# A change to a kernel

A Trainium2 kernel in Tile. Each change is traced through the code before it is run; then its result is given, and at the end why.

## The reference

~~~python
import numpy as np
import jax
import jax.numpy as jnp
def _softmax(x, axis=-1):
    return jax.nn.softmax(x, axis=axis)
def _gelu(x):
    return jax.nn.gelu(x, approximate=True)
def _silu(x):
    return jax.nn.silu(x)
def _sigmoid(x):
    return jax.nn.sigmoid(x)
def _layernorm(x, axis=-1, eps=1e-05):
    m = jnp.mean(x, axis=axis, keepdims=True)
    v = jnp.var(x, axis=axis, keepdims=True)
    return (x - m) / jnp.sqrt(v + eps)
def _scatter_add(tgt, idx, src, axis=0):
    return tgt.at[idx].add(src)
def _segment_sum(src, seg, n):
    return jax.ops.segment_sum(src, seg, n)
kernel_name = 'mk_seq_postln_d1_jaxref_r4_8a79c0'
def setup_inputs(seed: int=0):
    np.random.seed(seed)
    _w = jnp.asarray
    def _L0_attn_setup():
        import jax, jax.numpy as jnp
        import numpy as np
        from functools import partial
        B_, L_, H_, DIN_, K_, N_, R_ = (2, 512, 256, 512, 4, 16, 64)
        def _selective_scan(x, delta, A, Bm, Cm, D):
            dA = jnp.exp(jnp.einsum('bld,dn->bldn', delta, A))
            dBx = jnp.einsum('bld,bln->bldn', delta * x, Bm)
            b, l, d, n = dA.shape
            def step(z, inp):
                dA_t, dBx_t, c_t = inp
                z = dA_t * z + dBx_t
                y = jnp.einsum('bdn,bn->bd', z, c_t)
                return (z, y)
            z0 = jnp.zeros((b, d, n), x.dtype)
            _, ys = jax.lax.scan(step, z0, (jnp.moveaxis(dA, 1, 0), jnp.moveaxis(dBx, 1, 0), jnp.moveaxis(Cm, 1, 0)))
            y = jnp.moveaxis(ys, 0, 1)
            return y + x * D
        key = jax.random.key(seed)
        ks = jax.random.split(key, 9)
        s = lambda f: 1.0 / f ** 0.5
        A = jnp.tile(jnp.arange(1, N_ + 1, dtype=jnp.float32)[None, :], (DIN_, 1))
        return {'hidden_states': jax.random.normal(ks[0], (B_, L_, H_), jnp.float32), 'w_in': jax.random.normal(ks[1], (2 * DIN_, H_), jnp.float32) * s(H_), 'w_conv': jax.random.normal(ks[2], (DIN_, 1, K_), jnp.float32) * s(DIN_), 'w_xproj': jax.random.normal(ks[3], (R_ + 2 * N_, DIN_), jnp.float32) * s(DIN_), 'w_dt': jax.random.normal(ks[4], (DIN_, R_), jnp.float32) * s(R_), 'b_dt': jnp.zeros((DIN_,), jnp.float32), 'A_log': jnp.log(A), 'D': jnp.ones((DIN_,), jnp.float32), 'w_out': jax.random.normal(ks[5], (H_, DIN_), jnp.float32) * s(DIN_)}
    _L0_attn_in = _L0_attn_setup()
    def _L0_ffn_setup():
        import jax, jax.numpy as jnp
        import numpy as np
        NUM_HEADS = 16
        TOP_K = 2
        key = jax.random.key(seed)
        ks = jax.random.split(key, 5)
        B, S, D, E = (4, 512, 256, 8)
        scale = 0.02
        return {'x': jax.random.normal(ks[0], (B, S, D), dtype=jnp.float32), 'W_qkv': jax.random.normal(ks[1], (D, 3 * D), dtype=jnp.float32) * scale, 'b_qkv': jnp.zeros((3 * D,), dtype=jnp.float32), 'W_gate': jax.random.normal(ks[2], (D, E), dtype=jnp.float32) * scale, 'b_gate': jnp.zeros((E,), dtype=jnp.float32), 'W_experts': jax.random.normal(ks[3], (E, D, D), dtype=jnp.float32) * scale, 'b_experts': jnp.zeros((E, D), dtype=jnp.float32)}
    _L0_ffn_in = _L0_ffn_setup()
    _d = {'L0_attn_hidden_states': _L0_attn_in['hidden_states'], 'L0_attn_w_in': _L0_attn_in['w_in'], 'L0_attn_w_conv': _L0_attn_in['w_conv'], 'L0_attn_w_xproj': _L0_attn_in['w_xproj'], 'L0_attn_w_dt': _L0_attn_in['w_dt'], 'L0_attn_b_dt': _L0_attn_in['b_dt'], 'L0_attn_A_log': _L0_attn_in['A_log'], 'L0_attn_D': _L0_attn_in['D'], 'L0_attn_w_out': _L0_attn_in['w_out'], 'L0_ffn_W_qkv': _L0_ffn_in['W_qkv'], 'L0_ffn_b_qkv': _L0_ffn_in['b_qkv'], 'L0_ffn_W_gate': _L0_ffn_in['W_gate'], 'L0_ffn_b_gate': _L0_ffn_in['b_gate'], 'L0_ffn_W_experts': _L0_ffn_in['W_experts'], 'L0_ffn_b_experts': _L0_ffn_in['b_experts']}
    _x0 = _d['L0_attn_hidden_states']
    _d['L0_attn_hidden_states'] = jax.random.normal(jax.random.fold_in(jax.random.key(seed), 1), (8, 1024, 256), dtype=_x0.dtype)
    del _x0
    return _d
def reference(L0_attn_hidden_states, L0_attn_w_in, L0_attn_w_conv, L0_attn_w_xproj, L0_attn_w_dt, L0_attn_b_dt, L0_attn_A_log, L0_attn_D, L0_attn_w_out, L0_ffn_W_qkv, L0_ffn_b_qkv, L0_ffn_W_gate, L0_ffn_b_gate, L0_ffn_W_experts, L0_ffn_b_experts):
    def _L0_attn_ref(hidden_states, w_in, w_conv, w_xproj, w_dt, b_dt, A_log, D, w_out):
        import jax, jax.numpy as jnp
        import numpy as np
        from functools import partial
        B_, L_, H_, DIN_, K_, N_, R_ = (2, 512, 256, 512, 4, 16, 64)
        def _selective_scan(x, delta, A, Bm, Cm, D):
            dA = jnp.exp(jnp.einsum('bld,dn->bldn', delta, A))
            dBx = jnp.einsum('bld,bln->bldn', delta * x, Bm)
            b, l, d, n = dA.shape
            def step(z, inp):
                dA_t, dBx_t, c_t = inp
                z = dA_t * z + dBx_t
                y = jnp.einsum('bdn,bn->bd', z, c_t)
                return (z, y)
            z0 = jnp.zeros((b, d, n), x.dtype)
            _, ys = jax.lax.scan(step, z0, (jnp.moveaxis(dA, 1, 0), jnp.moveaxis(dBx, 1, 0), jnp.moveaxis(Cm, 1, 0)))
            y = jnp.moveaxis(ys, 0, 1)
            return y + x * D
        b, l, h = hidden_states.shape
        d_in, n = A_log.shape
        hs_res = hidden_states @ w_in.T
        hs, res = (hs_res[..., :d_in], hs_res[..., d_in:])
        xc = jnp.moveaxis(hs, 1, 2)
        xc = jax.lax.conv_general_dilated(xc, w_conv, window_strides=(1,), padding=[(K_ - 1, 0)], dimension_numbers=('NCH', 'OIH', 'NCH'), feature_group_count=d_in)
        hs = jax.nn.silu(jnp.moveaxis(xc, 1, 2))
        A = -jnp.exp(A_log)
        x_dbl = hs @ w_xproj.T
        dt, Bm, Cm = (x_dbl[..., :R_], x_dbl[..., R_:R_ + n], x_dbl[..., R_ + n:])
        delta = jax.nn.softplus(dt @ w_dt.T + b_dt)
        y = _selective_scan(hs, delta, A, Bm, Cm, D)
        y = y * jax.nn.silu(res)
        return y @ w_out.T
    def _L0_ffn_ref(x, W_qkv, b_qkv, W_gate, b_gate, W_experts, b_experts):
        import jax, jax.numpy as jnp
        import numpy as np
        NUM_HEADS = 16
        TOP_K = 2
        B, S, D = x.shape
        H = NUM_HEADS
        hd = D // H
        E = W_gate.shape[-1]
        qkv = (x @ W_qkv + b_qkv).reshape(B, S, 3, H, hd)
        q, k, v = (qkv[:, :, 0], qkv[:, :, 1], qkv[:, :, 2])
        attn = jnp.einsum('bqhd,bkhd->bhqk', q, k) / jnp.sqrt(jnp.asarray(hd, x.dtype))
        attn = jax.nn.softmax(attn, axis=-1)
        attn_out = jnp.einsum('bhqk,bkhd->bqhd', attn, v).reshape(B, S, D)
        gate = jax.nn.softmax(x @ W_gate + b_gate, axis=-1)
        top_g, top_i = jax.lax.top_k(gate, TOP_K)
        combine = jnp.sum(jax.nn.one_hot(top_i, E, dtype=x.dtype) * top_g[..., None], axis=2)
        expert_out = jnp.einsum('bsd,edf->bsef', x, W_experts) + b_experts
        moe_out = jnp.einsum('bsef,bse->bsf', expert_out, combine)
        return attn_out + moe_out
    x = L0_attn_hidden_states
    x = _layernorm(x + _L0_attn_ref(x, L0_attn_w_in, L0_attn_w_conv, L0_attn_w_xproj, L0_attn_w_dt, L0_attn_b_dt, L0_attn_A_log, L0_attn_D, L0_attn_w_out), axis=-1)
    x = _layernorm(x + _L0_ffn_ref(x, L0_ffn_W_qkv, L0_ffn_b_qkv, L0_ffn_W_gate, L0_ffn_b_gate, L0_ffn_W_experts, L0_ffn_b_experts), axis=-1)
    return x
_drawn_inputs = setup_inputs
def setup_inputs(seed=0):
    import zlib
    import numpy as np
    out = dict(_drawn_inputs(seed))
    spreads = {'L0_attn_b_dt': (0.0, 2.0),
     'L0_attn_D': (1.0, 0.6),
     'L0_ffn_b_qkv': (0.0, 0.1),
     'L0_ffn_b_gate': (0.0, 0.1),
     'L0_ffn_b_experts': (0.0, 0.329)}
    factors = {'L0_attn_w_xproj': 8.0,
     'L0_attn_w_dt': 8.0,
     'L0_attn_A_log': 28.819,
     'L0_ffn_W_qkv': 5.679}
    for name, (base, spread) in spreads.items():
        noise = np.random.default_rng([zlib.crc32(name.encode()), seed]).standard_normal(out[name].shape)
        drawn = base * np.exp(spread * noise) if base else spread * noise
        out[name] = jnp.asarray(drawn.astype(out[name].dtype))
    for name, factor in factors.items():
        out[name] = (out[name] * factor).astype(out[name].dtype)
    return out
~~~

## The kernel

This version passes the check below.

~~~python
from contextlib import ExitStack
import concourse.bass as bass
import concourse.tile as tile
from concourse import mybir
from concourse._compat import with_exitstack
from concourse.masks import make_identity
F32 = mybir.dt.float32
F32R = mybir.dt.float32r
AF = mybir.ActivationFunctionType
ALU = mybir.AluOpType
AX = mybir.AxisListType
PSUM = bass.MemoryType.PSUM
DRAM = bass.MemoryType.DRAM
P = 128
H = 256
DIN = 512
NS = 16
R = 64
KC = 4
CH = DIN // P
HK = H // P
LT = 512
NH = 16
HD = 16
NE = 8
EPS = 1e-5
def step(gen):
    if gen is not None:
        next(gen, None)
def drain(gen):
    if gen is not None:
        for _ in gen:
            pass
@with_exitstack
def scan_layer(ctx, tc, ident, eps, x, w_in, w_conv, w_x, w_dt, b_dt, a_log, d_skip, w_out, sel, rep, x2):
    nc = tc.nc
    NB, L, _ = x.shape
    NSTEP = L // LT
    TT = LT // P
    NQD, ND = 4, 8
    wp = ctx.enter_context(tc.tile_pool(name="s_w", bufs=1))
    p1 = ctx.enter_context(tc.tile_pool(name="s_1", bufs=1))
    p2 = ctx.enter_context(tc.tile_pool(name="s_2", bufs=2))
    p3 = ctx.enter_context(tc.tile_pool(name="s_3", bufs=3))
    ps_y = ctx.enter_context(tc.tile_pool(name="s_psy", bufs=1, space=PSUM))
    ps_a = ctx.enter_context(tc.tile_pool(name="s_psa", bufs=2, space=PSUM))
    ps_b = ctx.enter_context(tc.tile_pool(name="s_psb", bufs=2, space=PSUM))
    ps_m = ctx.enter_context(tc.tile_pool(name="s_psm", bufs=3, space=PSUM))
    dp = ctx.enter_context(tc.tile_pool(name="s_dram", bufs=2, space=DRAM))
    def load_x(b, s):
        t = p2.tile([P, TT, H], F32, tag="x", name=f"x_{b}_{s}")
        nc.sync.dma_start(t, x[b, s * LT : (s + 1) * LT, :].rearrange("(t p) h -> p t h", p=P))
        return t
    steps = [(b, s) for b in range(NB) for s in range(NSTEP)]
    first_x = load_x(*steps[0])
    wi = wp.tile([P, HK, 2 * DIN], F32, name="wi")
    nc.sync.dma_start(wi, w_in.rearrange("(k p) d -> p k d", p=P))
    wc = wp.tile([P, CH, KC], F32, name="wc")
    nc.sync.dma_start(wc, w_conv.rearrange("(c p) k -> p c k", p=P))
    wx = wp.tile([P, CH, R + 48], F32, name="wx")
    nc.vector.memset(wx, 0.0)
    wxr = w_x.rearrange("(c p) r -> p c r", p=P)
    nc.sync.dma_start(wx[:, :, 0 : R + NS], wxr[:, :, 0 : R + NS])
    nc.sync.dma_start(wx[:, :, R + 32 : R + 48], wxr[:, :, R + NS : R + 2 * NS])
    wd = wp.tile([R, DIN], F32, name="wd")
    nc.sync.dma_start(wd, w_dt)
    bd = wp.tile([P, CH], F32, name="bd")
    nc.sync.dma_start(bd, b_dt)
    dd = wp.tile([P, CH], F32, name="dd")
    nc.sync.dma_start(dd, d_skip)
    am = wp.tile([P, CH, NQD, NQD], F32, name="am")
    nc.sync.dma_start(am.rearrange("p c r q -> p (c r q)"), a_log)
    wo = wp.tile([P, CH, H], F32, name="wo")
    nc.sync.dma_start(wo, w_out.rearrange("(c p) h -> p c h", p=P))
    sl = wp.tile([P, NQD, 32], F32, name="sl")
    nc.sync.dma_start(sl.rearrange("p r m -> p (r m)"), sel)
    rp = wp.tile([R + 48, P], F32, name="rp")
    nc.sync.dma_start(rp[R : R + NS, :], rep)
    nc.sync.dma_start(rp[R + 32 : R + 48, :], rep)
    amf = am.rearrange("p c r q -> p (c r q)")
    nc.scalar.activation(amf, amf, AF.Exp)
    nc.vector.tensor_scalar_mul(amf, amf, -1.0)
    dg = wp.tile([P, CH, P], F32, name="dg")
    dw = wp.tile([P, CH, KC, P], F32, name="dw")
    for c in range(CH):
        nc.vector.tensor_scalar_mul(dg[:, c, :], ident, dd[:, c : c + 1])
        for k in range(KC):
            nc.vector.tensor_scalar_mul(dw[:, c, k, :], ident, wc[:, c, k : k + 1])
    half = wp.tile([P, TT], F32, name="half")
    nc.gpsimd.memset(half, -0.5)
    state = wp.tile([P, CH, NQD, NQD], F32, name="state")
    prev = {}
    def prep(i, out):
        b, s = steps[i]
        xt = out["x"]
        n_ = f"{b}_{s}"
        xT = p1.tile([P, HK, LT], F32, tag="xT", name=f"xT_{n_}")
        for k in range(HK):
            pt = ps_m.tile([P, LT], F32, tag="mm", name=f"pt_{n_}_{k}")
            for t in range(TT):
                nc.tensor.transpose(pt[:, t * P : (t + 1) * P], xt[:, t, k * P : (k + 1) * P], ident)
            nc.scalar.copy(xT[:, k, :], pt)
        yield
        hs = p2.tile([P, CH, KC - 1 + LT], F32, tag="hs", name=f"hs_{n_}")
        if s == 0:
            nc.gpsimd.memset(hs[:, :, 0 : KC - 1], 0.0)
        else:
            nc.scalar.copy(hs[:, :, 0 : KC - 1], prev["hs"][:, :, LT:])
        prev["hs"] = hs
        for c in range(CH):
            ph = ps_m.tile([P, LT], F32, tag="mm", name=f"ph_{n_}_{c}")
            for k in range(HK):
                nc.tensor.matmul(
                    ph, wi[:, k, c * P : (c + 1) * P], xT[:, k, :], start=(k == 0), stop=(k == HK - 1)
                )
            nc.scalar.copy(hs[:, c, KC - 1 :], ph)
            yield
        u = p2.tile([P, CH, LT], F32, tag="u", name=f"u_{n_}")
        for c in range(CH):
            pc = ps_m.tile([P, LT], F32, tag="mm", name=f"pc_{n_}_{c}")
            for k in range(KC):
                nc.tensor.matmul(pc, dw[:, c, k, :], hs[:, c, k : k + LT], start=(k == 0), stop=(k == KC - 1))
            nc.scalar.activation(u[:, c, :], pc, AF.Silu)
        g = p2.tile([P, CH, LT], F32, tag="g", name=f"g_{n_}")
        for c in range(CH):
            pr = ps_m.tile([P, LT], F32, tag="mm", name=f"pr_{n_}_{c}")
            for k in range(HK):
                nc.tensor.matmul(
                    pr, wi[:, k, DIN + c * P : DIN + (c + 1) * P], xT[:, k, :], start=(k == 0), stop=(k == HK - 1)
                )
            nc.scalar.activation(g[:, c, :], pr, AF.Silu)
        out["u"], out["g"] = u, g
        yield
        px = ps_m.tile([P, LT], F32, tag="mm", name=f"px_{n_}")
        for c in range(CH):
            nc.tensor.matmul(px[: R + 48, :], wx[:, c, :], u[:, c, :], start=(c == 0), stop=(c == CH - 1))
        xd = p1.tile([R + 48, LT], F32, tag="xd", name=f"xd_{n_}")
        nc.scalar.copy(xd, px[: R + 48, :])
        yield
        pb = ps_b.tile([P, LT], F32, tag="pb", name=f"pb_{n_}")
        nc.tensor.matmul(pb, rp[R : R + NS, :], xd[R : R + NS, :], start=True, stop=True)
        bt = p2.tile([P, 1, LT], F32, tag="bt", name=f"bt_{n_}")
        nc.scalar.copy(bt[:, 0, :], pb)
        pq = ps_m.tile([P, LT], F32, tag="mm", name=f"pq_{n_}")
        nc.tensor.matmul(pq, rp[R + 32 : R + 48, :], xd[R + 32 : R + 48, :], start=True, stop=True)
        ct = p2.tile([P, 1, LT], F32, tag="ct", name=f"ct_{n_}")
        nc.scalar.copy(ct[:, 0, :], pq)
        out["pb"], out["bt"], out["ct"] = pb, bt, ct
        yield
        out["dl"] = []
        for c in range(CH):
            pd = ps_m.tile([P, LT], F32, tag="mm", name=f"pd_{n_}_{c}")
            nc.tensor.matmul(pd, wd[:, c * P : (c + 1) * P], xd[0:R, :], start=True, stop=True)
            du = p2.tile([P, 2, LT], F32, tag="du", name=f"du_{n_}_{c}")
            nc.scalar.activation(du[:, 0, :], pd, AF.Softplus, bias=bd[:, c : c + 1])
            nc.gpsimd.tensor_mul(du[:, 1, :], du[:, 0, :], u[:, c, :])
            dl = dp.tile([NQD * ND, NQD, 2, LT], F32, tag=f"dl{c}", name=f"dl_{n_}_{c}")
            for q in range(NQD):
                nc.sync.dma_start(dl[:, q], du[32 * q : 32 * q + 32])
            out["dl"].append(dl)
        yield
    def load_quad(i, cr, o):
        c, r = divmod(cr, NQD)
        b, s = steps[i]
        t = p3.tile([P, NQD, 2, LT], F32, tag="ex", name=f"ex_{b}_{s}_{c}_{r}")
        src = o["dl"][c][ND * r : ND * r + ND].rearrange("d q a t -> d (q a t)")
        nc.sync.dma_start(
            t.rearrange("p q a t -> p (q a t)"), src.unsqueeze(0).to_broadcast([NS, ND, NQD * 2 * LT])
        )
        return t
    QUADS = CH * NQD
    cur = {"x": first_x}
    drain(prep(0, cur))
    loaded = [load_quad(0, cr, cur) for cr in range(2)]
    for i, (b, s) in enumerate(steps):
        n_ = f"{b}_{s}"
        nxt, gen = {}, None
        if i + 1 < len(steps):
            nxt["x"] = load_x(*steps[i + 1])
            gen = prep(i + 1, nxt)
        u, g, ct, bt, pb = cur["u"], cur["g"], cur["ct"], cur["bt"], cur["pb"]
        yg = p1.tile([P, CH, LT], F32, tag="yg", name=f"yg_{n_}")
        for c in range(CH):
            y = ps_y.tile([P, LT], F32, tag="y", name=f"y_{n_}_{c}")
            nc.tensor.matmul(y, dg[:, c, :], u[:, c, :], start=True, stop=True)
            for r in range(NQD):
                cr = c * NQD + r
                ex = loaded.pop(0)
                db = p2.tile([P, NQD, LT], F32, tag="db", name=f"db_{n_}_{c}_{r}")
                half_q = [P, NQD // 2, LT]
                nc.vector.tensor_mul(db[:, 0:2, :], ex[:, 0:2, 1, :], pb.unsqueeze(1).to_broadcast(half_q))
                nc.gpsimd.tensor_mul(db[:, 2:4, :], ex[:, 2:4, 1, :], bt.to_broadcast(half_q))
                z = p2.tile([P, NQD, LT], F32, tag="z", name=f"z_{n_}_{c}_{r}")
                for q in range(NQD):
                    da = ps_a.tile([P, LT], F32, tag="da", name=f"da_{n_}_{c}_{r}_{q}")
                    nc.scalar.activation(da, ex[:, q, 0, :], AF.Exp, scale=am[:, c, r, q : q + 1])
                    nc.vector.tensor_tensor_scan(
                        z[:, q, :], da, db[:, q, :],
                        0.0 if s == 0 else state[:, c, r, q : q + 1], ALU.mult, ALU.add,
                    )
                if s + 1 < NSTEP:
                    nc.scalar.copy(state[:, c, r, :], z[:, :, LT - 1])
                for h in range(2):
                    hq = slice(2 * h, 2 * h + 2)
                    nc.gpsimd.tensor_mul(z[:, hq, :], z[:, hq, :], ct.to_broadcast(half_q))
                for q in range(NQD):
                    nc.tensor.matmul(
                        y[32 * q : 32 * q + 32, :], sl[:, r, :], z[:, q, :], start=False, stop=True,
                        skip_group_check=True,
                    )
                step(gen)
                if cr + 2 < QUADS:
                    loaded.append(load_quad(i, cr + 2, cur))
                elif i + 1 < len(steps):
                    drain(gen)
                    loaded.append(load_quad(i + 1, cr + 2 - QUADS, nxt))
            nc.vector.tensor_mul(yg[:, c, :], y, g[:, c, :])
        xt = cur["x"]
        mv = p2.tile([P, TT, 2], F32, tag="ln_mv", name=f"mv_s{n_}")
        pos = []
        for t2 in range(TT // 2):
            po = ps_m.tile([P, 2, H], F32, tag="mm", name=f"po_{n_}_{t2}")
            for j in range(2):
                t = 2 * t2 + j
                for c in range(CH):
                    nc.tensor.matmul(
                        po[:, j, :], yg[:, c, t * P : (t + 1) * P], wo[:, c, :],
                        start=(c == 0), stop=(c == CH - 1),
                    )
            nc.vector.tensor_add(po, po, xt[:, 2 * t2 : 2 * t2 + 2, :])
            for j in range(2):
                st = p2.tile([P, 6], F32, tag="ln_st", name=f"st_s{n_}_{t2}_{j}")
                nc.vector.bn_stats(st, po[:, j, :])
                nc.vector.bn_aggr(mv[:, 2 * t2 + j, :], st)
            pos.append(po)
        ve = p2.tile([P, TT], F32, tag="ln_ve", name=f"ve_s{n_}")
        nc.vector.tensor_scalar_add(ve, mv[:, :, 1], EPS)
        rs = p2.tile([P, TT], F32, tag="ln_rs", name=f"rs_s{n_}")
        nc.gpsimd.tensor_tensor(rs, ve, half, ALU.pow)
        xo = p1.tile([P, TT, H], F32, tag="xo", name=f"xo_{n_}")
        for t in range(TT):
            nc.vector.tensor_scalar(
                xo[:, t, :], pos[t // 2][:, t % 2, :], mv[:, t, 0:1], rs[:, t : t + 1], ALU.subtract, ALU.mult
            )
        nc.sync.dma_start(x2[b][s * LT : (s + 1) * LT, :].rearrange("(t p) h -> p t h", p=P), xo)
        cur = nxt
@with_exitstack
def attention_moe_layer(ctx, tc, ident, x2, w_qkv, b_qk, b_v, w_gate, b_gate, w_exp, b_exp, out):
    nc = tc.nc
    NB = len(x2)
    S = x2[0].shape[0]
    NT = S // P
    QB = 512
    NQ = S // QB
    TQ = QB // P
    NP = NH // 2
    HC = P // HD
    KS = 4 * HD
    RING = 4
    LEAD = 22
    VW = HD + 1
    wp = ctx.enter_context(tc.tile_pool(name="a_w", bufs=1))
    p1 = ctx.enter_context(tc.tile_pool(name="a_1", bufs=1))
    p2 = ctx.enter_context(tc.tile_pool(name="a_2", bufs=2))
    p3 = ctx.enter_context(tc.tile_pool(name="a_3", bufs=3))
    p5 = ctx.enter_context(tc.tile_pool(name="a_5", bufs=5))
    ps_s = ctx.enter_context(tc.tile_pool(name="a_pss", bufs=3, space=PSUM))
    ps_a = ctx.enter_context(tc.tile_pool(name="a_psa", bufs=1, space=PSUM))
    ps_m = ctx.enter_context(tc.tile_pool(name="a_psm", bufs=1, space=PSUM))
    dp = ctx.enter_context(tc.tile_pool(name="a_dram", bufs=2, space=DRAM))
    wr = wp.tile([P, HK, 3 * H], F32, name="wr")
    nc.sync.dma_start(wr, w_qkv.rearrange("(k p) f -> p k f", p=P))
    bqk = wp.tile([P, 2, H // P], F32, name="bqk")
    nc.sync.dma_start(bqk, b_qk)
    bv = wp.tile([P, H], F32, name="bv")
    nc.sync.dma_start(bv, b_v.partition_broadcast(P))
    wg = wp.tile([P, HK, NE], F32, name="wg")
    nc.sync.dma_start(wg, w_gate.rearrange("(k p) e -> p k e", p=P))
    bg = wp.tile([P, NE], F32, name="bg")
    nc.sync.dma_start(bg, b_gate.partition_broadcast(P))
    we = wp.tile([P, HK, NE, H], F32, name="we")
    for k in range(HK):
        nc.sync.dma_start(we[:, k], w_exp[:, k * P : (k + 1) * P, :].rearrange("e p f -> p e f"))
    be = wp.tile([NE, H], F32, name="be")
    nc.sync.dma_start(be, b_exp)
    lower = wp.tile([P, NE, NE], F32, name="lower")
    nc.gpsimd.memset(lower, 1.0)
    nc.gpsimd.affine_select(
        out=lower, in_=lower, compare_op=ALU.is_gt, fill=0.0, base=0,
        pattern=[[1, NE], [-1, NE]], channel_multiplier=0,
    )
    half = wp.tile([P, NT], F32, name="ahalf")
    nc.gpsimd.memset(half, -0.5)
    vaug = []
    for i in range(2):
        t = wp.tile([P, NT, NH * VW + 32 - VW], F32, name=f"vaug{i}")
        nc.gpsimd.memset(t, 1.0)
        vaug.append(t)
    qst, kst = [], []
    for i in range(RING):
        t = wp.tile([KS + 2, 2, S], F32R, name=f"qst{i}")
        qst.append(t)
        t = wp.tile([KS + 2, 2, S], F32R, name=f"kst{i}")
        nc.gpsimd.memset(t[KS : KS + 2].bitcast(F32), 1.0)
        kst.append(t)
    def prep(b, o):
        acc = p2.tile([P, NT, H], F32, tag="acc", name=f"acc_{b}")
        nc.sync.dma_start(acc, x2[b].rearrange("(t p) h -> p t h", p=P))
        o["acc"] = acc
        yield
        xT = p1.tile([P, HK, S], F32, tag="xT", name=f"axT_{b}")
        for k in range(HK):
            for q in range(NQ):
                pt = ps_m.tile([P, QB], F32, tag="mm", name=f"apt_{b}_{k}_{q}")
                for t in range(TQ):
                    nc.tensor.transpose(
                        pt[:, t * P : (t + 1) * P], acc[:, q * TQ + t, k * P : (k + 1) * P], ident
                    )
                nc.scalar.copy(xT[:, k, q * QB : (q + 1) * QB], pt)
                yield
        o["d"] = []
        for c in range(H // P):
            d = dp.tile([2, P, 2, 2, S], F32, tag=f"qk{c}", name=f"qk_{b}_{c}")
            o["d"].append(d)
            for a in range(2):
                for q in range(NQ):
                    pq = ps_m.tile([P, QB], F32, tag="mm", name=f"pq_{b}_{c}_{a}_{q}")
                    for k in range(HK):
                        nc.tensor.matmul(
                            pq, wr[:, k, a * H + c * P : a * H + (c + 1) * P], xT[:, k, q * QB : (q + 1) * QB],
                            start=(k == 0), stop=(k == HK - 1),
                        )
                    hl = p3.tile([P, 2, QB], F32R, tag="hl", name=f"hl_{b}_{c}_{a}_{q}")
                    nc.scalar.activation(hl[:, 0, :], pq, AF.Identity, bias=bqk[:, a, c : c + 1])
                    nc.vector.scalar_tensor_tensor(
                        hl[:, 1, :], pq, bqk[:, a, c : c + 1], hl[:, 0, :].bitcast(F32), ALU.add, ALU.subtract
                    )
                    for i in range(2):
                        dst = d[a, :, :, i, :] if a == 0 else d[a, :, i, :, :]
                        nc.sync.dma_start(dst[:, :, q * QB : (q + 1) * QB], hl.bitcast(F32))
                    yield
        va = vaug[b % 2]
        o["v"] = va
        for t2 in range(NT // 2):
            pv = ps_m.tile([P, 2, H], F32, tag="mm", name=f"pv_{b}_{t2}")
            for j in range(2):
                t = 2 * t2 + j
                for k in range(HK):
                    nc.tensor.matmul(
                        pv[:, j, :], xT[:, k, t * P : (t + 1) * P], wr[:, k, 2 * H :],
                        start=(k == 0), stop=(k == HK - 1),
                    )
            for j in range(2):
                nc.vector.tensor_add(
                    va[:, 2 * t2 + j, 0 : NH * VW].rearrange("p (h d) -> p h d", d=VW)[:, :, 0:HD],
                    pv[:, j, :].rearrange("p (h d) -> p h d", d=HD), bv.rearrange("p (h d) -> p h d", d=HD),
                )
            yield
        pg = ps_m.tile([P, NT, NE], F32, tag="mm", name=f"pg_{b}")
        for t in range(NT):
            for k in range(HK):
                nc.tensor.matmul(
                    pg[:, t, :], xT[:, k, t * P : (t + 1) * P], wg[:, k, :], start=(k == 0), stop=(k == HK - 1)
                )
        lg = p2.tile([P, NT, NE], F32, tag="lg", name=f"lg_{b}")
        nc.vector.tensor_add(lg, pg, bg.unsqueeze(1).to_broadcast([P, NT, NE]))
        yield
        mx = p2.tile([P, NT, 1], F32, tag="gmx", name=f"gmx_{b}")
        nc.vector.tensor_reduce(mx[:, :, 0], lg, AX.X, ALU.max)
        ex = p2.tile([P, NT, NE], F32, tag="gex", name=f"gex_{b}")
        nc.vector.tensor_sub(ex, lg, mx.to_broadcast([P, NT, NE]))
        nc.scalar.activation(ex, ex, AF.Exp)
        sm = p2.tile([P, NT, 1], F32, tag="gsm", name=f"gsm_{b}")
        nc.vector.tensor_reduce(sm[:, :, 0], ex, AX.X, ALU.add)
        nc.vector.reciprocal(sm, sm)
        nc.vector.tensor_mul(ex, ex, sm.to_broadcast([P, NT, NE]))
        full = [P, NT, NE, NE]
        other = lg.unsqueeze(2).to_broadcast(full)
        own = lg.unsqueeze(3).to_broadcast(full)
        gt = p1.tile(full, F32, tag="ggt", name=f"ggt_{b}")
        nc.vector.tensor_tensor(gt, other, own, ALU.is_gt)
        eq = p1.tile(full, F32, tag="geq", name=f"geq_{b}")
        nc.vector.tensor_tensor(eq, other, own, ALU.is_equal)
        nc.gpsimd.tensor_mul(eq, eq, lower.unsqueeze(1).to_broadcast(full))
        nc.gpsimd.tensor_add(gt, gt, eq)
        rk = p2.tile([P, NT, NE], F32, tag="grk", name=f"grk_{b}")
        nc.vector.tensor_reduce(rk, gt, AX.X, ALU.add)
        cb = p2.tile([P, NT, NE], F32, tag="gcb", name=f"gcb_{b}")
        nc.vector.scalar_tensor_tensor(cb, rk, 1.5, ex, ALU.is_lt, ALU.mult)
        yield
        cT = p1.tile([NE, S], F32, tag="gcT", name=f"gcT_{b}")
        for q in range(NQ):
            pc = ps_m.tile([P, QB], F32, tag="mm", name=f"pc_{b}_{q}")
            for t in range(TQ):
                nc.tensor.matmul(
                    pc[:NE, t * P : (t + 1) * P], cb[:, q * TQ + t, :], ident, start=True, stop=True
                )
            nc.scalar.copy(cT[:, q * QB : (q + 1) * QB], pc[:NE, :])
            yield
        for t2 in range(NT // 2):
            pb = ps_m.tile([P, 2, H], F32, tag="mm", name=f"pb_{b}_{t2}")
            for j in range(2):
                t = 2 * t2 + j
                nc.tensor.matmul(pb[:, j, :], cT[:, t * P : (t + 1) * P], be, start=True, stop=True)
            nc.vector.tensor_add(acc[:, 2 * t2 : 2 * t2 + 2, :], pb, acc[:, 2 * t2 : 2 * t2 + 2, :])
            yield
        for t in range(NT):
            for e2 in range(NE // 2):
                pe = ps_m.tile([P, 2, H], F32, tag="mm", name=f"pe_{b}_{t}_{e2}")
                for k in range(HK):
                    nc.tensor.matmul(
                        pe.rearrange("p e f -> p (e f)"), xT[:, k, t * P : (t + 1) * P],
                        we[:, k, 2 * e2 : 2 * e2 + 2, :].rearrange("p e f -> p (e f)"),
                        start=(k == 0), stop=(k == HK - 1),
                    )
                for j in range(2):
                    e = 2 * e2 + j
                    nc.vector.scalar_tensor_tensor(
                        acc[:, t, :], pe[:, j, :], cb[:, t, e : e + 1], acc[:, t, :], ALU.mult, ALU.add
                    )
                yield
    pairs = [(b, p) for b in range(NB) for p in range(NP)]
    work = [{} for _ in range(NB)]
    def load_pair(i):
        b, p = pairs[i]
        for hh in range(2):
            h = 2 * p + hh
            c, r = divmod(h, HC)
            d = work[b]["d"][c]
            for a, t in ((0, qst[i % RING]), (1, kst[i % RING])):
                src = d[a, HD * r : HD * r + HD].rearrange("d i j s -> (d i j) s")
                nc.sync.dma_start(t[0:KS, hh, :].bitcast(F32), src)
    def maxima():
        for i, (b, p) in enumerate(pairs):
            qt_, kt_ = qst[i % RING], kst[i % RING]
            mn = p2.tile([P, 2 * NT], F32, tag="mn", name=f"mn_{b}_{p}")
            for hh in range(2):
                for t in range(NT):
                    s = ps_s.tile([P, S], F32, tag="s", name=f"sm_{b}_{p}_{hh}_{t}")
                    for kh in range(NQ):
                        cols = slice(kh * QB, (kh + 1) * QB)
                        nc.tensor.matmul(
                            s[:, cols], qt_[0:KS, hh, t * P : (t + 1) * P], kt_[0:KS, hh, cols],
                            start=True, stop=True,
                        )
                    m = hh * NT + t
                    nc.vector.tensor_reduce(mn[:, m : m + 1], s, AX.X, ALU.max, negate=True)
                    if m == 2 * NT - 1:
                        pt = ps_m.tile([P, P], F32, tag="mm", name=f"pm_{b}_{p}")
                        nc.tensor.transpose(pt[: 2 * NT, :], mn, ident)
                        mr = p2.tile([2 * NT, 2, P], F32R, tag="mr", name=f"mr_{b}_{p}")
                        nc.scalar.copy(mr[:, 0, :], pt[: 2 * NT, :])
                        nc.vector.tensor_sub(mr[:, 1, :], pt[: 2 * NT, :], mr[:, 0, :].bitcast(F32))
                        for g in range(2):
                            for l in range(2):
                                nc.sync.dma_start(
                                    qt_[KS + l : KS + l + 1, g, :].bitcast(F32),
                                    mr[g * NT : (g + 1) * NT, l, :].bitcast(F32),
                                )
                    yield
    def weigh(av, va, kt, p, es):
        for q in range(NQ):
            for hh in range(2):
                j = 2 * q + hh
                h = 2 * p + hh
                nc.tensor.matmul(
                    av[32 * j : 32 * j + 32, :], va[:, kt, VW * h : VW * h + 32], es[hh][:, q * QB : (q + 1) * QB],
                    start=(kt == 0), stop=(kt == NT - 1),
                )
    def weighted(i):
        b, p = pairs[i]
        qt_, kt_ = qst[i % RING], kst[i % RING]
        va, acc = work[b]["v"], work[b]["acc"]
        av = ps_a.tile([P, QB], F32, tag="av", name=f"av_{b}_{p}")
        waiting = []
        for kt in range(NT):
            es = []
            for hh in range(2):
                s = ps_s.tile([P, S], F32, tag="s", name=f"sc_{b}_{p}_{kt}_{hh}")
                for q in range(NQ):
                    cols = slice(q * QB, (q + 1) * QB)
                    nc.tensor.matmul(
                        s[:, cols], kt_[:, hh, kt * P : (kt + 1) * P], qt_[:, hh, cols], start=True, stop=True
                    )
                e = p5.tile([P, S], F32, tag="es", name=f"es_{b}_{p}_{kt}_{hh}")
                nc.scalar.activation(e, s, AF.Exp, scale=HD**-0.5)
                es.append(e)
                if hh == 0 and waiting:
                    weigh(av, va, *waiting.pop(0))
                if hh == 1:
                    waiting.append((kt, p, es))
                yield
        for w in waiting:
            weigh(av, va, *w)
        avs = p2.tile([P, QB], F32, tag="avs", name=f"avs_{b}_{p}")
        nc.scalar.copy(avs, av)
        pt = ps_m.tile([P, TQ, NQ, 2, 32], F32, tag="mm", name=f"pa_{b}_{p}")
        for t in range(TQ):
            nc.tensor.transpose(
                pt[:, t].rearrange("p q h s -> p (q h s)"), avs[:, t * P : (t + 1) * P], ident
            )
        rc = p2.tile([P, TQ, NQ, 2, 1], F32, tag="rc", name=f"rc_{b}_{p}")
        nc.vector.reciprocal(rc, pt[:, :, :, :, HD : HD + 1])
        ot = p2.tile([P, NQ, TQ, 2, HD], F32, tag="ot", name=f"ot_{b}_{p}")
        for q in range(NQ):
            nc.vector.tensor_mul(
                ot[:, q], pt[:, :, q, :, 0:HD], rc[:, :, q].to_broadcast([P, TQ, 2, HD])
            )
        dst = acc[:, :, 2 * HD * p : 2 * HD * (p + 1)]
        nc.gpsimd.tensor_add(dst, dst, ot.rearrange("p q t h d -> p (q t) (h d)"))
    drain(prep(0, work[0]))
    for i in range(RING):
        load_pair(i)
    mx = maxima()
    for _ in range(LEAD):
        step(mx)
    for i, (b, p) in enumerate(pairs):
        if p == 0:
            gen, tick = (prep(b + 1, work[b + 1]) if b + 1 < NB else None), 0
        if p == NP - RING and i + RING < len(pairs):
            assert len(work[b + 1]["d"]) == 2
        for _ in weighted(i):
            step(mx)
            tick += 4
            if tick >= 5:
                tick -= 5
                step(gen)
            if p == NP - 2 and gen is not None:
                step(gen)
        if i + RING < len(pairs):
            load_pair(i + RING)
        if p == NP - 2:
            drain(gen)
        if p < NP - 1:
            continue
        acc = work[b]["acc"]
        mv = p2.tile([P, NT, 2], F32, tag="ln_mv", name=f"mv_a{b}")
        for t in range(NT):
            st = p2.tile([P, 6], F32, tag="ln_st", name=f"st_a{b}_{t}")
            nc.vector.bn_stats(st, acc[:, t, :])
            nc.vector.bn_aggr(mv[:, t, :], st)
        ve = p2.tile([P, NT], F32, tag="ln_ve", name=f"ve_a{b}")
        nc.vector.tensor_scalar_add(ve, mv[:, :, 1], EPS)
        rs = p2.tile([P, NT], F32, tag="ln_rs", name=f"rs_a{b}")
        nc.gpsimd.tensor_tensor(rs, ve, half, ALU.pow)
        for t in range(NT):
            nc.vector.tensor_scalar(
                acc[:, t, :], acc[:, t, :], mv[:, t, 0:1], rs[:, t : t + 1], ALU.subtract, ALU.mult
            )
        nc.sync.dma_start(out[b].rearrange("(t p) h -> p t h", p=P), acc)
        work[b].clear()
@with_exitstack
def tile_kernel(
    ctx: ExitStack, tc, x, w_in, w_conv, w_x, w_dt, b_dt, a_log, d_skip, w_out, sel, rep,
    w_qkv, b_qk, b_v, w_gate, b_gate, w_exp, b_exp, out,
):
    nc = tc.nc
    cpool = ctx.enter_context(tc.tile_pool(name="const", bufs=1))
    dpool = ctx.enter_context(tc.tile_pool(name="x2", bufs=1, space=DRAM))
    ident = cpool.tile([P, P], F32, name="ident")
    make_identity(nc, ident)
    eps = cpool.tile([P, 1], F32, name="eps")
    nc.gpsimd.memset(eps, EPS)
    NB, L, _ = x.shape
    x2 = [dpool.tile([L, H], F32, tag=f"x2_{b}", name=f"x2_{b}") for b in range(NB)]
    scan_layer(tc, ident, eps, x, w_in, w_conv, w_x, w_dt, b_dt, a_log, d_skip, w_out, sel, rep, x2)
    attention_moe_layer(tc, ident, x2, w_qkv, b_qk, b_v, w_gate, b_gate, w_exp, b_exp, out)
def kernel(**inputs):
    import numpy as np
    import concourse.bacc as bacc
    from concourse.bass_utils import run_bass_kernel_spmd
    i = {k.removeprefix("L0_attn_").removeprefix("L0_ffn_"): np.asarray(v) for k, v in inputs.items()}
    b_qkv = i["b_qkv"]
    laid = {
        "x": i["hidden_states"],
        "w_in": i["w_in"].T,
        "w_conv": i["w_conv"].reshape(DIN, KC),
        "w_x": i["w_xproj"].T,
        "w_dt": i["w_dt"].T,
        "b_dt": i["b_dt"].reshape(CH, P).T,
        "a_log": i["A_log"].reshape(CH, 4, 4, 8, NS).transpose(4, 3, 0, 2, 1).reshape(P, CH * 16),
        "d_skip": i["D"].reshape(CH, P).T,
        "w_out": i["w_out"].T,
        "sel": np.tile(np.eye(8, dtype=np.float32)[:, None, None, :] * np.eye(4, dtype=np.float32)[None, :, :, None], (NS, 1, 1, 1)).reshape(P, 4 * 32),
        "rep": np.repeat(np.eye(NS, dtype=np.float32), 8, axis=1),
        "w_qkv": i["W_qkv"],
        "b_qk": b_qkv[: 2 * H].reshape(2, H // P, P).transpose(2, 0, 1),
        "b_v": b_qkv[2 * H :],
        "w_gate": i["W_gate"],
        "b_gate": i["b_gate"],
        "w_exp": i["W_experts"],
        "b_exp": i["b_experts"],
    }
    nc = bacc.Bacc("TRN2", target_bir_lowering=False, num_devices=1)
    arrays, args = {}, []
    for name, a in laid.items():
        a = np.ascontiguousarray(a)
        arrays[f"in_{name}"] = a
        args.append(nc.dram_tensor(f"in_{name}", a.shape, mybir.dt.from_np(a.dtype), kind="ExternalInput").ap())
    out = nc.dram_tensor("out_0", laid["x"].shape, F32, kind="ExternalOutput").ap()
    with tile.TileContext(nc) as tc:
        tile_kernel(tc, *args, out)
    r = run_bass_kernel_spmd(nc, [arrays], core_ids=[0])
    return r.results[0]["out_0"]
~~~

## The check

Each version is built for the chip and then run in the instruction-level simulator with its race detector on. The run must end, and the outputs must be finite and agree with the reference within bounds. A version can fail by a data race, a semaphore race, a deadlock, NaN or inf, wrong values, a read of memory that it has not written, or a refusal by the build. The simulator fills memory that was never written with NaN and refuses most reads of bytes that still belong to an earlier tile. Tile gives a tile its slot at its first write; tiles of one tag take their slots in the order in which the code first writes them, while other ready work may be reordered; a deadlock over slots is found when the kernel is built. The race detector takes semaphore waits and drains, with what follows from them, as order. Queue order serves between TensorE's matmuls and transposes, except in the row-tile case below; on another engine it does not order a compute instruction's write after an earlier compute instruction's read, whatever the distance. It also counts as data races, when nothing orders them, two engines on one PSUM bank and 32-partition quadrant, reads included; two matmuls from different row tiles of one tiling mode into one bank and quadrant; and two Pool instructions in which different Q7 cores both read or both write the same 16 partitions, the cores being counted from each operand's start partition. A wait on an engine's compute instruction covers its earlier compute instructions. Most reads of SBUF or PSUM bytes last written under another tensor's name are refused, padding included.

## Change 1, to the kernel above

~~~diff
--- before.py
+++ after.py
@@ -256,8 +256,9 @@
     NP = NH // 2
     HC = P // HD
     KS = 4 * HD
-    RING = 4
+    RING = 3
     LEAD = 22
+    TILES = 2 * NT
     VW = HD + 1
     wp = ctx.enter_context(tc.tile_pool(name="a_w", bufs=1))
     p1 = ctx.enter_context(tc.tile_pool(name="a_1", bufs=1))
@@ -296,10 +297,11 @@
         t = wp.tile([P, NT, NH * VW + 32 - VW], F32, name=f"vaug{i}")
         nc.gpsimd.memset(t, 1.0)
         vaug.append(t)
-    qst, kst = [], []
+    qmx, kmx, qst, kst = [], [], [], []
     for i in range(RING):
-        t = wp.tile([KS + 2, 2, S], F32R, name=f"qst{i}")
-        qst.append(t)
+        qmx.append(wp.tile([P, S], F32R, name=f"qmx{i}"))
+        kmx.append(wp.tile([P, S], F32R, name=f"kmx{i}"))
+        qst.append(wp.tile([KS + 2, 2, S], F32R, name=f"qst{i}"))
         t = wp.tile([KS + 2, 2, S], F32R, name=f"kst{i}")
         nc.gpsimd.memset(t[KS : KS + 2].bitcast(F32), 1.0)
         kst.append(t)
@@ -421,134 +423,153 @@
                 yield
     pairs = [(b, p) for b in range(NB) for p in range(NP)]
     work = [{} for _ in range(NB)]
+    def rows_of(i, a):
+        b, p = pairs[i]
+        c, r = divmod(2 * p, HC)
+        return work[b]["d"][c][a, HD * r : HD * r + 2 * HD].rearrange("d i j s -> (d i j) s")
+    def load_max(i):
+        if i < len(pairs):
+            for a, t in ((0, qmx[i % RING]), (1, kmx[i % RING])):
+                nc.sync.dma_start(t.bitcast(F32), rows_of(i, a))
     def load_pair(i):
-        b, p = pairs[i]
-        for hh in range(2):
-            h = 2 * p + hh
-            c, r = divmod(h, HC)
-            d = work[b]["d"][c]
+        if i < len(pairs):
             for a, t in ((0, qst[i % RING]), (1, kst[i % RING])):
-                src = d[a, HD * r : HD * r + HD].rearrange("d i j s -> (d i j) s")
-                nc.sync.dma_start(t[0:KS, hh, :].bitcast(F32), src)
+                for hh in range(2):
+                    nc.sync.dma_start(t[0:KS, hh, :].bitcast(F32), rows_of(i, a)[KS * hh : KS * hh + KS])
     def maxima():
         for i, (b, p) in enumerate(pairs):
-            qt_, kt_ = qst[i % RING], kst[i % RING]
-            mn = p2.tile([P, 2 * NT], F32, tag="mn", name=f"mn_{b}_{p}")
-            for hh in range(2):
-                for t in range(NT):
-                    s = ps_s.tile([P, S], F32, tag="s", name=f"sm_{b}_{p}_{hh}_{t}")
-                    for kh in range(NQ):
-                        cols = slice(kh * QB, (kh + 1) * QB)
+            qt_, kt_ = qmx[i % RING], kmx[i % RING]
+            mh = p2.tile([P, 2, NT, NQ], F32, tag="mh", name=f"mh_{b}_{p}")
+            for t in range(NT):
+                for kh in range(NQ):
+                    s = ps_s.tile([P, 2, QB], F32, tag="s", name=f"sm_{b}_{p}_{t}_{kh}")
+                    for hh in range(2):
+                        rows = slice(KS * hh, KS * hh + KS)
                         nc.tensor.matmul(
-                            s[:, cols], qt_[0:KS, hh, t * P : (t + 1) * P], kt_[0:KS, hh, cols],
+                            s[:, hh, :], qt_[rows, t * P : (t + 1) * P], kt_[rows, kh * QB : (kh + 1) * QB],
                             start=True, stop=True,
                         )
-                    m = hh * NT + t
-                    nc.vector.tensor_reduce(mn[:, m : m + 1], s, AX.X, ALU.max, negate=True)
-                    if m == 2 * NT - 1:
-                        pt = ps_m.tile([P, P], F32, tag="mm", name=f"pm_{b}_{p}")
-                        nc.tensor.transpose(pt[: 2 * NT, :], mn, ident)
-                        mr = p2.tile([2 * NT, 2, P], F32R, tag="mr", name=f"mr_{b}_{p}")
-                        nc.scalar.copy(mr[:, 0, :], pt[: 2 * NT, :])
-                        nc.vector.tensor_sub(mr[:, 1, :], pt[: 2 * NT, :], mr[:, 0, :].bitcast(F32))
-                        for g in range(2):
-                            for l in range(2):
-                                nc.sync.dma_start(
-                                    qt_[KS + l : KS + l + 1, g, :].bitcast(F32),
-                                    mr[g * NT : (g + 1) * NT, l, :].bitcast(F32),
-                                )
+                    nc.vector.tensor_reduce(mh[:, :, t, kh], s, AX.X, ALU.max)
                     yield
-    def weigh(av, va, kt, p, es):
+            mn = p2.tile([P, TILES], F32, tag="mn", name=f"mn_{b}_{p}")
+            nc.vector.tensor_reduce(mn.rearrange("p (h t) -> p h t", h=2), mh, AX.X, ALU.max, negate=True)
+            load_max(i + RING)
+            pt = ps_m.tile([P, P], F32, tag="mm", name=f"pm_{b}_{p}")
+            nc.tensor.transpose(pt[:TILES, :], mn, ident)
+            mr = p2.tile([TILES, 2, P], F32R, tag="mr", name=f"mr_{b}_{p}")
+            nc.scalar.copy(mr[:, 0, :], pt[:TILES, :])
+            nc.vector.tensor_sub(mr[:, 1, :], pt[:TILES, :], mr[:, 0, :].bitcast(F32))
+            for hh in range(2):
+                for l in range(2):
+                    nc.sync.dma_start(
+                        qst[i % RING][KS + l : KS + l + 1, hh, :].bitcast(F32),
+                        mr[hh * NT : (hh + 1) * NT, l, :].bitcast(F32),
+                    )
+    live = {}
+    def score(n):
+        i, m = divmod(n, TILES)
+        kt, hh = divmod(m, 2)
+        qt_, kt_ = qst[i % RING], kst[i % RING]
+        s = ps_s.tile([P, S], F32, tag="s", name=f"sc_{i}_{kt}_{hh}")
+        for q in range(NQ):
+            cols = slice(q * QB, (q + 1) * QB)
+            nc.tensor.matmul(s[:, cols], kt_[:, hh, kt * P : (kt + 1) * P], qt_[:, hh, cols], start=True, stop=True)
+        e = live[n] = p5.tile([P, S], F32, tag="es", name=f"es_{i}_{kt}_{hh}")
+        nc.scalar.activation(e, s, AF.Exp, scale=HD**-0.5)
+        if m == TILES - 1:
+            load_pair(i + RING)
+    def weigh(n):
+        i, m = divmod(n, TILES)
+        kt = m // 2
+        b, p = pairs[i]
+        va = work[b]["v"]
+        if kt == 0:
+            live["av"] = ps_a.tile([P, QB], F32, tag="av", name=f"av_{i}")
+        av = live["av"]
+        es = [live.pop(n), live.pop(n + 1)]
         for q in range(NQ):
             for hh in range(2):
-                j = 2 * q + hh
-                h = 2 * p + hh
+                j, h = 2 * q + hh, 2 * p + hh
                 nc.tensor.matmul(
-                    av[32 * j : 32 * j + 32, :], va[:, kt, VW * h : VW * h + 32], es[hh][:, q * QB : (q + 1) * QB],
-                    start=(kt == 0), stop=(kt == NT - 1),
+                    av[32 * j : 32 * j + 32, :], va[:, kt, VW * h : VW * h + 32],
+                    es[hh][:, q * QB : (q + 1) * QB], start=(kt == 0), stop=(kt == NT - 1),
                 )
-    def weighted(i):
+        if kt == NT - 1:
+            avs = live["avs"] = p2.tile([P, QB], F32, tag="avs", name=f"avs_{i}")
+            nc.scalar.copy(avs, av)
+    def collect(i):
         b, p = pairs[i]
-        qt_, kt_ = qst[i % RING], kst[i % RING]
-        va, acc = work[b]["v"], work[b]["acc"]
-        av = ps_a.tile([P, QB], F32, tag="av", name=f"av_{b}_{p}")
-        waiting = []
-        for kt in range(NT):
-            es = []
-            for hh in range(2):
-                s = ps_s.tile([P, S], F32, tag="s", name=f"sc_{b}_{p}_{kt}_{hh}")
-                for q in range(NQ):
-                    cols = slice(q * QB, (q + 1) * QB)
-                    nc.tensor.matmul(
-                        s[:, cols], kt_[:, hh, kt * P : (kt + 1) * P], qt_[:, hh, cols], start=True, stop=True
-                    )
-                e = p5.tile([P, S], F32, tag="es", name=f"es_{b}_{p}_{kt}_{hh}")
-                nc.scalar.activation(e, s, AF.Exp, scale=HD**-0.5)
-                es.append(e)
-                if hh == 0 and waiting:
-                    weigh(av, va, *waiting.pop(0))
-                if hh == 1:
-                    waiting.append((kt, p, es))
-                yield
-        for w in waiting:
-            weigh(av, va, *w)
-        avs = p2.tile([P, QB], F32, tag="avs", name=f"avs_{b}_{p}")
-        nc.scalar.copy(avs, av)
-        pt = ps_m.tile([P, TQ, NQ, 2, 32], F32, tag="mm", name=f"pa_{b}_{p}")
+        avs, acc = live.pop("avs"), work[b]["acc"]
+        pt = ps_m.tile([P, TQ, NQ, 2, 32], F32, tag="mm", name=f"pa_{i}")
         for t in range(TQ):
             nc.tensor.transpose(
                 pt[:, t].rearrange("p q h s -> p (q h s)"), avs[:, t * P : (t + 1) * P], ident
             )
-        rc = p2.tile([P, TQ, NQ, 2, 1], F32, tag="rc", name=f"rc_{b}_{p}")
+        rc = p2.tile([P, TQ, NQ, 2, 1], F32, tag="rc", name=f"rc_{i}")
         nc.vector.reciprocal(rc, pt[:, :, :, :, HD : HD + 1])
-        ot = p2.tile([P, NQ, TQ, 2, HD], F32, tag="ot", name=f"ot_{b}_{p}")
+        ot = p2.tile([P, NQ, TQ, 2, HD], F32, tag="ot", name=f"ot_{i}")
         for q in range(NQ):
             nc.vector.tensor_mul(
                 ot[:, q], pt[:, :, q, :, 0:HD], rc[:, :, q].to_broadcast([P, TQ, 2, HD])
             )
         dst = acc[:, :, 2 * HD * p : 2 * HD * (p + 1)]
         nc.gpsimd.tensor_add(dst, dst, ot.rearrange("p q t h d -> p (q t) (h d)"))
-    drain(prep(0, work[0]))
-    for i in range(RING):
-        load_pair(i)
-    mx = maxima()
-    for _ in range(LEAD):
-        step(mx)
-    for i, (b, p) in enumerate(pairs):
-        if p == 0:
-            gen, tick = (prep(b + 1, work[b + 1]) if b + 1 < NB else None), 0
-        if p == NP - RING and i + RING < len(pairs):
-            assert len(work[b + 1]["d"]) == 2
-        for _ in weighted(i):
-            step(mx)
-            tick += 4
-            if tick >= 5:
-                tick -= 5
-                step(gen)
-            if p == NP - 2 and gen is not None:
-                step(gen)
-        if i + RING < len(pairs):
-            load_pair(i + RING)
-        if p == NP - 2:
-            drain(gen)
-        if p < NP - 1:
-            continue
+    def normalize(b):
         acc = work[b]["acc"]
         mv = p2.tile([P, NT, 2], F32, tag="ln_mv", name=f"mv_a{b}")
         for t in range(NT):
             st = p2.tile([P, 6], F32, tag="ln_st", name=f"st_a{b}_{t}")
             nc.vector.bn_stats(st, acc[:, t, :])
             nc.vector.bn_aggr(mv[:, t, :], st)
+            if t % 2:
+                yield
         ve = p2.tile([P, NT], F32, tag="ln_ve", name=f"ve_a{b}")
         nc.vector.tensor_scalar_add(ve, mv[:, :, 1], EPS)
         rs = p2.tile([P, NT], F32, tag="ln_rs", name=f"rs_a{b}")
         nc.gpsimd.tensor_tensor(rs, ve, half, ALU.pow)
+        yield
+        yield
         for t in range(NT):
             nc.vector.tensor_scalar(
                 acc[:, t, :], acc[:, t, :], mv[:, t, 0:1], rs[:, t : t + 1], ALU.subtract, ALU.mult
             )
+            if t % 2:
+                yield
         nc.sync.dma_start(out[b].rearrange("(t p) h -> p t h", p=P), acc)
-        work[b].clear()
+    drain(prep(0, work[0]))
+    for i in range(RING):
+        load_max(i)
+        load_pair(i)
+    ALL = TILES * len(pairs)
+    PER = TILES * NP
+    eng = mybir.EngineType
+    with tc.manual_schedule(engines={eng.PE, eng.Activation, eng.DVE, eng.Pool}):
+        mx = maxima()
+        for _ in range(LEAD):
+            step(mx)
+        gens = []
+        for n in range(ALL + 6):
+            b, m = divmod(n, PER)
+            if m == 8 and b + 1 < NB:
+                gens.append(prep(b + 1, work[b + 1]))
+            if m == PER - LEAD - 2:
+                while gens:
+                    drain(gens.pop(0))
+            step(mx)
+            if n % 2 == 0 and 0 <= n - 4 < ALL:
+                weigh(n - 4)
+            if n < ALL:
+                score(n)
+            done = (n - 6) // TILES - 1
+            if (n - 6) % TILES == 0 and 0 <= done < len(pairs):
+                collect(done)
+                if done % NP == NP - 1:
+                    gens.insert(0, normalize(done // NP))
+            elif gens and m % 7 != 6:
+                if next(gens[0], gens) is gens:
+                    gens.pop(0)
+        while gens:
+            drain(gens.pop(0))
 @with_exitstack
 def tile_kernel(
     ctx: ExitStack, tc, x, w_in, w_conv, w_x, w_dt, b_dt, a_log, d_skip, w_out, sel, rep,
~~~

### Trace

**Step 1, the diff in order.**
- Constants: `RING` goes from 4 to 3, and `TILES = 2 * NT` is new.
- Rings: new `qmx{i}` and `kmx{i}`, each [128, S] F32R, serve the maxima. `qst` and `kst` remain for the scores.
- Loads: `rows_of`, `load_max` and `load_pair` read the DRAM tiles `qk{c}`.
- `maxima`: tag `s` (ps_s, two banks) now holds both heads of one 512-column block. New tag `mh`; `mn`, `mr` and `mm` are used in a tail.
- `weighted` is split into `score(n)`, `weigh(n)` and `collect(i)`, joined by `live`. Tags are `s`, `es`, `av`, `avs`, `mm`, `rc` and `ot`.
- The layer norm becomes the generator `normalize(b)`.
- The driver is one flat loop `for n in range(ALL + 6)` under `tc.manual_schedule`.

**Step 2, numbers.** x is (8, 1024, 256), so NB=8, S=1024, NT=8, QB=512, NQ=2, TQ=4, NP=8 and HC=8. KS=64, TILES=16, `len(pairs)`=64, ALL=1024, PER=128.

**Step 3, space.** The ring takes 3·(4096+4096+8192+8192) = 73728 bytes per partition, against 65536 before. The other weights take about 43 KB, p1 16 KB, p2 about 28 KB, p3 12 KB and p5 20 KB. The sum is near 190 KiB, against the 208 KiB that the Trainium skill's SBUF page calls usable. PSUM is 3·2 + 1 + 1 = 8 banks. Both fit.

**Step 4, `rows_of`.** For p=3, `divmod(6, 8)` gives c=0, r=6, so `d[a, 96:128]` becomes 32·2·2 = 128 rows. For p=4, c=1 and r=0. The start head is always even, so the two heads stay in one chunk: head 0 is rows 0:64 and head 1 is rows 64:128. `load_pair` takes `[KS*hh : KS*hh+KS]`, the same rows as before. `qmx` and `kmx` are filled over all 128 partitions by `load_max(0..2)` before any matmul.

**Step 5, row tiles in the maxima.** Do the two K=64 matmuls share a bank? They come from row tiles 0 and 64. `s[:, hh, :]` is 512 fp32, exactly one 2 KiB bank, so hh=0 and hh=1 hit different banks. The PSUM page's collision between row tiles needs one bank, so it does not arise. Each matmul covers its own bank with `start=True`. A later user of the slot waits for the reader of the old tile, and that reader waited for both matmuls.

**Step 6, reductions.** `tensor_reduce(mh[:, :, t, kh], s, AX.X, max)` turns [128, 2, 512] into [128, 2]. Over t and kh, all 32 cells of `mh` are written. The second reduce turns [128, 2, 8, 2] into `mn` viewed as [128, 2, 8], negated once. Column hh·8+t matches `mr[hh*NT:(hh+1)*NT]`. The values agree with the old form.

**Step 7, lead of the maxima.** The tail of pair i runs at generator step 16(i+1)+1. By loop n, 23+n steps have run, so the tail falls at n=16i−6. Scores of pair i begin at n=16i. For i=0 the tail is step 17, within the 22 lead steps. For i=1 it is n=10, before 16. Rows 64 and 65 of `qst[i%3]` are thus written before their first read. Pair i−3 was last scored at n=16i−33, so no live data is overwritten.

**Step 8, is `work[b]["d"]` ready?** `load_max(8)` comes from the tail of pair 5, at n=74. `prep(1)` joins at n=8, and `d` is complete after about 13 of its steps. For batch 2, `prep(2)` joins at n=136 behind `normalize(0)`, which has about ten steps. `load_max(16)` comes at n=202. Both are in time, and m=104 drains whatever is left.

**Step 9, slots under fixed order.** At even n, `weigh(n-4)` pops `es` n−4 and n−3 and then `score(n)` allocates, so five buffers suffice. `mm` with one buffer is never held across a yield. `av` of pair i is copied at n=16i+18, and the next `av` starts at n=16i+20. No slot cycle shows. `acc` of batch b+1 is loaded only after `normalize(b-1)` has been emptied, since that one is inserted at the front of `gens`. The builder's handling of `manual_schedule` is not printed.

**Step 10, `weigh` at the end.** The last call needs n−4=1022, so n=1026, which is inside the range. The last score is n=1023. `avs` of pair 63 is therefore written.

**Step 11, does `collect` reach every pair?** The condition is `(n - 6) % TILES == 0` with `done = (n - 6) // TILES - 1`. At n=6, done is −1 and is skipped. At n=22, done=0, after `avs` at n=18. In the middle, n=134 gives done=7, and `normalize(0)` is inserted. For done=63, n must be 6+16·64 = 1030. The loop is `range(ALL + 6)` = `range(1030)`, whose last value is 1029. There (1029−6)//16−1 = 62. The last hit is n=1014, giving done=62.

**Step 12, consequence.** `collect(63)` is never called. `gens.insert(0, normalize(done // NP))` for batch 7 requires done=63, as 63 % 8 == 7, so `normalize(7)` is never created. Can the closing `while gens: drain(...)` supply it? It only drains what was inserted, and nothing after the loop calls `collect` or `normalize`. The only write of `out[b]` is the last line of `normalize`. So `out[0]` to `out[6]` are written, and `out[7]`, 1024×256 values, never is.

**Step 13, form of the failure.** No instruction in the kernel reads `out[7]`, so the simulator refuses no read of it. The output is inspected after the run. Memory never written is filled with NaN, so batch 7 comes back non-finite. If the harness started the output at zero, it would be wrong values instead.

**Step 14, weighing.** Rings, banks, row tiles and slot order close. The loop bound is short by one on every schedule. The forecast is a run that ends with NaN in the last batch of the output. Less likely are wrong values through a zeroed output buffer, or a slot deadlock under the manual schedule.

Verdict before the run: it produces NaN or inf (chance of passing: 3 in 100).

### Result

The version produced NaN or inf.

~~~text
output 0 (8, 1024, 256): relative error nan (under 2e-2 is asked for); farthest at (7, 0, 0): nan for 0.28613948822021484; 262144 of 2097152 elements are not finite
~~~

## Trying a fix

Steps 11 and 12 found this fault: `range(ALL + 6)` ends at 1029, so `collect(63)` and `normalize(7)` never run. The message agrees: its 262144 non-finite elements are 1024·256, one whole batch, and (7, 0, 0) lies in `out[7]`. The loop must reach n=1030.

~~~diff
--- before.py
+++ after.py
@@ -549,5 +549,5 @@
             step(mx)
         gens = []
-        for n in range(ALL + 6):
+        for n in range(ALL + 7):
             b, m = divmod(n, PER)
             if m == 8 and b + 1 < NB:
~~~

At n=1030, `done` is 63, so `collect(63)` takes the `avs` written at n=1026 and `normalize(7)` is inserted; the closing drain stores `out[7]`. The added round has m=6 and starts no `prep`, `weigh` or `score`, and takes no new slot tags. The first run was built and ended, so a deadlock is unlikely. The remaining risk is a wrong value in another batch, which the NaN in the relative error could have hidden. Chance of passing: 93 in 100.

The patched version passed the check.

The pass confirms that the one missing trip was the whole failure that the check saw: `collect(63)` and `normalize(7)` now run, and the outputs agree with the reference within bounds, so no wrong value was hidden behind the NaN. The patched version was not run on a chip. The patch cures the fault, adds no order and gives up nothing of the change.

## Why change 1 failed

The rule that decides the case is loop arithmetic in the code: a work item whose stage is delayed needs the loop to reach its trip, or code after the loop to run that stage. The earlier kernel had no such tail, since it called `weighted(i)` and normalized inside `for i, (b, p) in enumerate(pairs)`, which visits every pair. A chip would also lack the last batch and return whatever the output buffer held (not run).

The trace in hindsight. Steps 11 and 12 decided the case, and they hold. The result settles step 13's doubt about a zero-filled output. Step 9 left the builder's handling of `manual_schedule` open; that the version built and ran to a comparison, and that the patched version passed, settles the slot-deadlock doubt of step 14 for this builder. The space, row-tile and ring-order arguments of steps 3, 5 and 7 agree with that pass.

To carry over. When nested loops are flattened into one software-pipelined counter with delayed stages, solve each delayed stage's condition for the last work item and compare that trip with the last value of `range`; where the loop stops short, code after it must run the stage. Then check that the only store of each output slice is reached from it.
